# A change to a kernel

A Trainium2 kernel in raw Bass for eight cores. Each change is traced through the code before it is run; then its result is given, and at the end why.

## The inputs

From the reference program:

~~~python
kernel_name = 'mk_hybrid_d1_jaxref_r4_1b2991'
~~~

The reference program's inputs, by name, type and shape, before any split over the cores:

~~~text
L0_attn_a_x: float32 [2, 1024, 1024]
L0_attn_a_w_attn: float32 [3072, 1024]
L0_attn_a_w_proj: float32 [1024, 1024]
L0_attn_a_adapter_wte: float32 [10, 1024]
L0_attn_a_gating: float32 [1]
L0_attn_b_Wqk_w: float32 [256, 1024]
L0_attn_b_Wqk_b: float32 [256]
L0_attn_b_Wv_w: float32 [128, 1024]
L0_attn_b_Wv_b: float32 [128]
L0_attn_b_Wo_w: float32 [1024, 128]
L0_attn_b_Wo_b: float32 [1024]
L0_ffn_W_base: float32 [1024, 1024]
L0_ffn_b_base: float32 [1024]
L0_ffn_W_router: float32 [8, 1024]
L0_ffn_b_router: float32 [8]
L0_ffn_lora_A: float32 [8, 1024, 16]
L0_ffn_lora_B: float32 [8, 16, 1024]
~~~

## The kernel

This version passes the check below. Parts that the changes do not touch are left out, as marked.

~~~python
from contextlib import ExitStack
import concourse.bass as bass
from concourse import mybir
F32 = mybir.dt.float32
I32 = mybir.dt.int32
F32R = mybir.dt.float32r
BF16 = mybir.dt.bfloat16
ALU = mybir.AluOpType
ACT = mybir.ActivationFunctionType
AX = mybir.AxisListType
P = 128
NCORES = 8
BATCHES = 2
SHARE = NCORES // BATCHES
T = 1024
C = 1024
TT = T // P
CC = C // P
HALF = 512
OWN = T // SHARE
OT = OWN // P
NH, HD = 32, 32
G = NH * HD // P
# ... lines 24 to 29 left out
MASKED = -1e30
# ... lines 31 to 38 left out
JOBS = 11
Q0, Q1, K0, K1, KEYS_VALUES, V0, V1, SCORES0, SCORES1, TURN0, TURN1 = range(JOBS)
class Heads:
    def __init__(self):
        order = ((0, 1), (7, 1), (1, 1), (6, 1), (2, 1), (5, 1), (3, 1), (4, 1), (0, 0), (3, 0), (1, 0), (2, 0))
        self.main = [(t, max(t * P, h * HALF), (h + 1) * HALF) for t, h in order]
        order = ((2, 0), (4, 1), (5, 1), (6, 0), (7, 0), (7, 1), (6, 1), (3, 0), (1, 0), (4, 0), (0, 0), (5, 0))
        self.max = [(t, h * HALF, min((h + 1) * HALF, (t + 1) * P), t if h == 0 else 4 + t) for t, h in order]
        self.n = len(self.main)
        self.items = self.n + 1
        self.slots = 4 * self.n
# ... lines 50 to 56 stand in the diff
def build_program(nc, x_in, w_qkv, w_proj, adapter, gating, rope_cos, rope_sin, w_base, b_base, w_lora_in,
                  b_router, w_lora_out, wb_qkv, bb_qkv, wb_out, bb_out, own_share, own_rows, out):
    with ExitStack() as ctx:
        top = nc.sbuf_usable_end
        class Region:
            def __init__(self, start):
                self.at = start
            def __call__(self, name, shape, dtype):
# ... lines 65 to 67 left out
                t = nc.alloc_sbuf_tensor_at(name, shape, dtype, offset=self.at)
                self.at += (n + 31) // 32 * 32
                assert self.at <= top, (name, self.at, top)
                return t
            def split(self, name, shape):
                return [self(f"{name}_{s}", shape, F32R) for s in ("hi", "lo")]
        def sem(name):
            return ctx.enter_context(nc.semaphore(name))
        def scratch(name, shape):
            return nc.dram_tensor(name, shape, F32, kind="Internal").ap()
        def raw(ap):
            return ap.bitcast(F32)
# ... lines 80 to 86 stand in the diff
        gate = keep("gate", [P, 1], F32)
        b_rout = keep("b_rout", [P, NE], F32)
        b_qkv = keep("b_qkv", [P, 3], F32)
        share = keep("share", [P, SHARE], F32)
        rows = keep("rows", [P, OT], I32)
        xt = keep.split("xt", [P, CC, T])
        dense = Region(keep.at)
        X = dense("X", [P, TT, C], F32)
        over_w = dense.at
# ... lines 96 to 99 left out
        over_sp = Region(dense.at)
# ... lines 101 to 103 left out
        at_lb_raw = dense.at
        over_raw = Region(dense.at)
# ... lines 106 to 127 left out
        phl = att.split("prob", [P, HA.ring, HALF])
# ... lines 129 to 131 left out
        rot = att("rot", [P, T], F32)
        over_tables = att.at
        assert over_tables == over_w
        cos = att("cos", [P, T], F32)
        sin = att("sin", [P, T], F32)
        wq = [att.split(f"wq{p}", [P, CC, P]) for p in range(3)]
        wq_raw = att("wq_raw", [P, CC, P], F32)
        assert att.at == over_w + (2 * T + 7 * CC * P) * 4
        qst = att("qst", [98, 4, T], F32R)
        kst = att("kst", [98, 4, T], F32R)
# ... lines 142 to 150 left out
        src = [att.split(f"src{p}", [P, T]) for p in "qk"]
        turn = att("turn", [P, T], F32)
# ... lines 153 to 201 left out
        def aux(g, job):
# ... lines 203 to 209 left out
        c_set = sem("c_set")
        c_in, at_in, at_hi, at_lo = sem("c_in"), sem("at_in"), sem("at_hi"), sem("at_lo")
        akv_mm, akv_out, akv_tr = sem("akv_mm"), sem("akv_out"), sem("akv_tr")
# ... lines 213 to 220 left out
        class AttentionSems:
            def __init__(self, n):
                self.max_ready, self.max_used = sem(f"{n}max_ready"), sem(f"{n}max_used")
                self.m_ready, self.mh_done = sem(f"{n}m_ready"), sem(f"{n}mh_done")
                self.st_ready, self.exp_done = sem(f"{n}st_ready"), sem(f"{n}exp_done")
# ... lines 226 to 232 stand in the diff
                self.v_hi, self.v_lo, self.fill = sem(f"{n}v_hi"), sem(f"{n}v_lo"), sem(f"{n}fill")
                self.aug_in = [sem(f"{n}aug_in{i}") for i in range(2)]
                self.stk_in = [sem(f"{n}stk_in{i}") for i in range(4)]
        a_vt_in, y_added = sem("a_vt_in"), sem("y_added")
        SA = AttentionSems("a_")
# ... lines 238 to 250 left out
        turned, sin_done, cos_done, rope_done = sem("turned"), sem("sin_done"), sem("cos_done"), sem("rope_done")
# ... lines 252 to 260 left out
        class DenseSems:
            def __init__(self, n, parts):
                self.w_in = [sem(f"{n}w_in{i}") for i in range(parts)]
                self.w_hi, self.w_lo = sem(f"{n}w_hi"), sem(f"{n}w_lo")
# ... lines 265 to 277 left out
        def dve_norm_statistics(dve, i, t):
# ... lines 279 to 285 left out
            dve.tensor_scalar(rs[:, 0, t:t + 1], mv[:, t, 1:2], EPS, None, ALU.add).then_inc(ln_stat, 1)
        def dve_norm_scale(dve, i, t):
# ... lines 288 to 292 left out
            dve.scalar_tensor_tensor(out=tmp, in0=inv, scalar=inv, in1=var, op0=ALU.mult,
                                     op1=ALU.mult).then_inc(ln_scale, 1)
            dve.wait_ge(ln_scale, n + 2)
            dve.tensor_scalar(tmp, tmp, -0.5, 1.5, ALU.mult, ALU.add).then_inc(ln_scale, 1)
            dve.wait_ge(ln_scale, n + 3)
            dve.tensor_tensor(inv, inv, tmp, ALU.mult).then_inc(ln_scale, 1)
            dve.wait_ge(ln_scale, n + 4)
            if i == 0:
                dve.scalar_tensor_tensor(out=tmp, in0=mv[:, t, 0:1], scalar=-1.0, in1=inv, op0=ALU.mult,
                                         op1=ALU.mult).then_inc(ln_shift, 1)
# ... lines 303 to 305 left out
            dve.tensor_scalar(xn[:, t % 2, :], norm_from(i, t), mv[:, t, 0:1], inv,
                              ALU.subtract, ALU.mult).then_inc(ln_xn, 1)
        def dve_norm_lo(dve, i, t, alone):
            dve.wait_ge(ln_hi, TT * i + t + 1)
            dve.tensor_tensor(norm_to(i, 1, t), norm_bank(t, alone), raw(norm_to(i, 0, t)), ALU.subtract).then_inc(ln_lo, 1)
# ... lines 311 to 346 left out
        def sp_load_x(sp, source, parts=range(4)):
# ... lines 348 to 351 left out
        def sp_start(sp):
# ... lines 353 to 355 left out
            sp.dma_start(cos[:], rope_cos).then_inc(tab_in, 16)
# ... lines 357 to 360 left out
            sp.dma_start(share[:], own_share.broadcast_to([P, SHARE])).then_inc(c_in, 16)
            sp.dma_start(rows[:], own_rows).then_inc(c_in, 16)
            sp_a_weights(sp, 0, 1)
            sp_a_weights(sp, 0, 2)
# ... lines 365 to 382 stand in the diff
            for part in range(3):
                pool_a_weights_lo(pool, 0, part)
        def act_start(act):
            for t in range(TT + 2):
                act_norm_step(act, 0, t, alone=True)
                if t in FIRST_WEIGHTS_AT:
                    act_a_weights_hi(act, 0, FIRST_WEIGHTS_AT[t])
# ... lines 390 to 396 stand in the diff
                    dve.wait_ge(x_ld[t // 2], 16)
                dve_norm_step(dve, 0, t, alone=True)
# ... lines 399 to 405 stand in the diff
                pe_norm_step(pe, 0, t, alone=True)
                if t in EARLY_AT:
                    n = EARLY_AT.index(t)
                    if n == 0:
                        pe.wait_ge(ln_lo, TT // 2)
                    for o, a, x, start, stop in early_products[n * per_step:(n + 1) * per_step]:
                        if (n * per_step) % (3 * CC) == 0 and start:
                            pe.wait_ge(SA.w_lo, n * per_step // (3 * CC) + 1)
# ... lines 414 to 427 left out
        def pe_max(pe, g, v, first=False, last=False):
# ... lines 429 to 444 left out
            diag = k1 == (qt + 1) * P
            bank = max_bank(n)
            mm = pe.matmul(bank[:, 0:k1 - k0], qst[0:96, j % 4, qt * P:(qt + 1) * P], kst[0:96, j % 4, k0:k1],
                           start=True, stop=True)
            if diag:
                mm = pe.matmul(bank[:, k1 - k0 - P:k1 - k0], ident16[:], mask_max[:], start=False, stop=True,
                               skip_group_check=True)
            mm.then_inc(SA.max_ready, 1)
        def dve_max(dve, g, v, first=False, last=False):
# ... lines 454 to 457 left out
            if i == 1 and not (first and v == 1):
# ... lines 459 to 462 left out
                bank = max_bank(n)[0:TT, 0:P]
                dve.tensor_scalar(m_row[0][:, h % 2, :], bank, -1.0, None, ALU.mult).then_inc(SA.mh_done, 1)
                dve.wait_ge(SA.mh_done, hb + h + 1)
                dve.scalar_tensor_tensor(out=m_row[1][:, h % 2, :], in0=bank, scalar=-1.0,
                                         in1=raw(m_row[0][:, h % 2, :]), op0=ALU.mult,
                                         op1=ALU.subtract).then_inc(SA.max_used, 1)
# ... lines 469 to 475 left out
            if i == HA.n - 1:
                lo, n2 = 4, 4
                dve.wait_ge(SA.max_used, HA.items * hb + n + 1)
                dve.tensor_tensor(m_part[:, j % 2, lo:lo + n2], m_part[:, j % 2, lo:lo + n2],
                                  m_part[:, j % 2, 8:8 + n2], ALU.max).then_inc(SA.m_ready, 1)
        def sp_max_rows(sp, g, h, last=False):
            sp.wait_ge(SA.max_used, HA.items * (4 * g) + turn_index(h + 1, last) + 1)
            for s in range(2):
                sp.dma_start(raw(qst[96 + s:97 + s, h % 4, :]), raw(m_row[s][:, h % 2, :])).then_inc(SA.aug_in[h % 2], 16)
        def sp_stack(sp, g, h, first=False, parts=(0, 1)):
            rows = slice(h * HD, (h + 1) * HD)
            sp.wait_ge(SA.src_lo, rope_count(g, 2 * parts[-1] + 1))
            if not first:
                sp.wait_ge(SA.pv_done, HA.slots * (g - 1) + HA.n * (h + 1))
            for part in parts:
                stack, order = ((qst, (0, 1, 0)), (kst, (0, 0, 1)))[part]
                for i, s in enumerate(order):
                    sp.dma_start(raw(stack[32 * i:32 * i + HD, h, :]),
                                 raw(src[part][s][rows, :])).then_inc(SA.stk_in[h], 16)
        def pe_scores(pe, g, k, first=False):
            j, c = divmod(k, HA.n)
            u = HA.slots * (g) + k
            if c == 0:
                pe.wait_ge(SA.aug_in[j % 2], 32 * (2 * g + j // 2 + 1))
# ... lines 500 to 512 stand in the diff
            scores = main_bank(u)[:, 0:q1 - q0]
            act.wait_ge(SA.st_ready, u + 1)
            act.activation(scores, scores, ACT.Exp, scale=SCALE_A).then_inc(SA.exp_done, 1)
        def act_hi(act, g, k):
            kt, q0, q1 = HA.main[k % HA.n]
            u = HA.slots * g + k
            act.wait_ge(SA.exp_done, u + 1)
            if u >= HA.ring:
                act.wait_ge(SA.pv_done, u - HA.ring + 1)
            act.copy(phl[0][:, u % HA.ring, 0:q1 - q0], main_bank(u)[:, 0:q1 - q0]).then_inc(SA.hi_done, 1)
        def dve_lo(dve, g, k):
            kt, q0, q1 = HA.main[k % HA.n]
            u = HA.slots * g + k
# ... lines 526 to 531 stand in the diff
            if k < 0:
                g, k = g - 1, k + HA.slots
            j, c = divmod(k, HA.n)
# ... lines 535 to 541 stand in the diff
                pe.wait_ge(SA.y_in, y_index(g, j, half))
            for s in range(2):
                mm = pe.matmul(y_bank_a[:, q0 - half * HALF:q1 - half * HALF], vst[:, kt, value_slot(g, j), :],
                               phl[s][:, u % HA.ring, 0:q1 - q0], start=(kt == 0 and s == 0),
                               stop=True, skip_group_check=True)
# ... lines 547 to 549 left out
        def act_y(act, g, j, half):
            n = y_index(g, j, half)
            act.wait_ge(SA.pv_done, HA.slots * g + HA.n * j + HA.last[half] + 1)
# ... lines 553 to 555 left out
        def sp_y(sp, g, j, half):
            n = y_index(g, j, half)
            sp.wait_ge(SA.y_in, n + 1)
            if g and j == 0 and half == 1:
                sp.wait_ge(y_mul, g)
            heads, cols, at = slice(32 * j, 32 * j + 32), slice(half * HALF, (half + 1) * HALF), 32 * j + 16 * half
            sp.dma_start(y[heads, cols], y_out[0:32, n % 2, :]).then_inc(SA.y_rows[n % 2], 16)
            sp.dma_start(y_low[heads, cols], y_out[32:64, n % 2, :]).then_inc(SA.y_rows[n % 2], 16)
            sp.dma_start(d_col[at:at + 16, :], y_out[64:65, n % 2, :]).then_inc(SA.y_rows[n % 2], 16)
        def result_at(g, k):
            if k >= 0 and k in HA.result:
                return g, *HA.result[k]
            if g and k + HA.slots in HA.result:
                return g - 1, *HA.result[k + HA.slots]
# ... lines 570 to 578 left out
        PROJECT_AT = {Q0: range(41, 48), Q1: range(0, 7), K0: range(7, 14), K1: range(14, 21), V0: range(25, 30), V1: range(30, 35)}
        KEYS_VALUES_AT, TURN_KEYS_AT = range(21, 25), 26
        SCORES_AT, TURN_V_AT = (36, 37), (38, 39)
        COPY_OUT_AT = {0: Q0, 7: Q1, 14: K0, 21: K1, 30: V0, 35: V1}
        ADAPTER_EVICT, ADAPTER_OUT_AT = 25, (37, 38)
# ... lines 584 to 591 stand in the diff
        def proj_count(g, job):
            part = (Q0, Q1, K0, K1, V0, V1).index(job)
            return (part + 2) // 2 if g == 0 else 6 * g - 3 + part + 1
        def job_bank(g, job):
            return banks[:, 7, :] if (g, job) == (1, Q0) else aux(g, job)
        def pe_job(pe, g, job):
            part, half = {Q0: (0, 0), Q1: (0, 1), K0: (1, 0), K1: (1, 1), V0: (2, 0), V1: (2, 1)}[job]
            pe.wait_ge(SA.w_lo, 3 * g + part + 1)
            if (g, job) == (1, Q0):
                pe.wait_ge(a_vt_in, 2)
            elif part == 0:
                pe.wait_ge(SA.v_lo, 2 * (g - 1) + half + 1)
            elif part == 1:
                pe.wait_ge(SA.raw_in, rope_count(g, half))
            elif half == 0:
# ... lines 607 to 610 left out
            for c in range(CC):
                for a, x in PRODUCTS:
                    yield (job_bank(g, job), wq[part][a][:, c, :], xt[x][:, c, half * HALF:(half + 1) * HALF],
                           c == 0 and (a, x) == (0, 0), c == CC - 1 and (a, x) == PRODUCTS[-1])
        def pe_job_step(pe, products, slots, k):
            at, n = slots.index(k), len(slots)
            for _ in range(PROJECTION * at // n, PROJECTION * (at + 1) // n):
                o, a, x, start, stop = next(products)
                mm = pe.matmul(o, a, x, start=start, stop=stop)
                if stop:
                    mm.then_inc(SA.proj_done, 1)
        def pe_a_adapter(pe, g, half):
            pe.wait_ge(ak_in, g + 1)
            pe.wait_ge(SA.src_lo, rope_count(g, half) if g else 1)
# ... lines 625 to 629 left out
        def pe_a_adapter_keys_values(pe, g, step, steps):
# ... lines 631 to 637 left out
            for part, c in [divmod(i, CC) for i in range(step * n, (step + 1) * n)]:
# ... lines 639 to 641 left out
                if c == CC - 1:
                    mm.then_inc(akv_mm, 1)
        def act_a_adapter_keys_values(act, g):
            out = aux(g, KEYS_VALUES)
            act.wait_ge(akv_mm, 2 * g + 2)
# ... lines 647 to 656 left out
        def dve_a_adapter_keys_values(dve, g):
            dve.wait_ge(akv_tr, g + 1)
            dve.tensor_tensor(v_cur[:, 1, :], aux(g, KEYS_VALUES)[0:AK, P:2 * P], raw(v_cur[:, 0, :]),
                              ALU.subtract).then_inc(av_lo, 1)
# ... lines 661 to 671 left out
        def sp_a_adapter_values(sp, g):
            sp.wait_ge(av_lo, g + 1)
            sp.dma_start(av_dram[:, :, g * P:(g + 1) * P].rearrange("s k c -> k s c"), raw(v_cur[:])).then_inc(av_out, 16)
        def pe_a_values(pe, g, half):
            pe.wait_ge(a_vt_in, 2 * g + half + 1)
            pe.wait_ge(asc_in, 2 * g + half + 1)
            for t in range(TT // 2):
                cols = slice(half * HALF + t * P, half * HALF + (t + 1) * P)
                mm = pe.transpose(aux(g, TURN0 + half)[:, t * P:(t + 1) * P], vt[:, cols], ident[:])
            mm.then_inc(SA.aux, 1)
        def value_runs(g, half):
            first = value_slot(g, 0)
            n = min(4, VSLOTS - first)
            turned = aux(g, TURN0 + half).rearrange("p (t j d) -> p t j d", t=TT // 2, d=HD)
# ... lines 686 to 690 left out
        def act_a_values(act, g, half):
            act.wait_ge(SA.aux, 2 * g + half + 1)
            if g:
                act.wait_ge(SA.pv_done, HA.slots * (g - 1) + 3 * HA.n)
# ... lines 695 to 702 left out
        def act_a_copy_out(act, g, job):
            act.wait_ge(SA.proj_done, proj_count(g, job))
# ... lines 705 to 712 left out
            act.wait_ge(SA.src_lo, rope_count(g, job) - 2)
            half = job % 2
            act.copy(turn[:, half * HALF:(half + 1) * HALF], job_bank(g, job)).then_inc(SA.raw_in, 1)
        def act_a_adapter_out(act, g, half):
            act.wait_ge(asc_ready, 2 * g + half + 1)
            act.wait_ge(SA.src_lo, rope_count(g, 3))
            cols = slice(half * HALF, (half + 1) * HALF)
            act.copy(turn[0:4 * AK, cols], aux(g, SCORES0 + half)[0:4 * AK]).then_inc(asc_in, 1)
        def act_a_rope_hi(act, g, i):
            p, cols = i // 2, slice(i % 2 * HALF, (i % 2 + 1) * HALF)
            act.wait_ge(rope_done, rope_count(g, i))
            act.wait_ge(SA.stk_in[3], 96 * g)
            act.copy(src[p][0][:, cols], turn[:, cols]).then_inc(SA.src_hi, 1)
        def dve_a_rope(dve, g, i):
            n, cols = rope_count(g, i), slice(i % 2 * HALF, (i % 2 + 1) * HALF)
            dve.wait_ge(SA.raw_in, n)
            dve.wait_ge(rope_done, n - 2)
            dve.stream_shuffle(rot[:, cols], turn[:, cols], [(i + HD // 2) % HD for i in range(HD)]).then_inc(turned, 1)
            dve.wait_ge(turned, n)
            dve.tensor_tensor(rot[:, cols], rot[:, cols], sin[:, cols], ALU.mult).then_inc(sin_done, 1)
        def first_room(p):
            return slice(p * HALF, (p + 1) * HALF)
        def act_first_copy(act, p, half):
            if half:
                act.wait_ge(SA.proj_done, p + 1)
# ... lines 738 to 742 left out
        def act_first_hi(act, p, half):
            if half:
                act.wait_ge(rope_done, p + 1)
            else:
                act.wait_ge(early_dve, 4 * p + 4)
            act.copy(src[p][0][:, half * HALF:(half + 1) * HALF],
                     turn[:, first_room(p)]).then_inc(SA.src_hi if half else early_act, 1)
        def dve_first_rope(dve, p, half):
            copied = (SA.raw_in if half else early_act, p + 1)
            steps = [(early_dve, 4 * p + i) for i in range(1, 5)]
            if half:
                steps = [(later, p + 1) for later in (turned, cos_done, sin_done, rope_done)]
            x, x_turned, cols = turn[:, first_room(p)], rot[:, first_room(p)], slice(half * HALF, (half + 1) * HALF)
            dve.wait_ge(*copied)
            dve.stream_shuffle(x_turned, x, [(i + HD // 2) % HD for i in range(HD)]).then_inc(steps[0][0], 1)
            dve.wait_ge(*steps[0])
            dve.tensor_tensor(x, x, cos[:, cols], ALU.mult).then_inc(steps[1][0], 1)
            dve.tensor_tensor(x_turned, x_turned, sin[:, cols], ALU.mult).then_inc(steps[2][0], 1)
            dve.wait_ge(*steps[1])
            dve.wait_ge(*steps[2])
            dve.tensor_tensor(x, x, x_turned, ALU.add).then_inc(steps[3][0], 1)
        def dve_first_lo(dve, p, half):
            cols = slice(half * HALF, (half + 1) * HALF)
# ... lines 766 to 780 stand in the diff
                sp.wait_ge(SA.w_lo, n)
            sp.dma_start(wq_raw[:], w_qkv[g, p]).then_inc(SA.w_in, 16)
        def act_a_weights_hi(act, g, p):
            act.wait_ge(SA.w_in, 16 * (3 * g + p) + 16)
            act.copy(wq[p][0][:], wq_raw[:]).then_inc(SA.w_hi, 1)
# ... lines 786 to 801 stand in the diff
            sp.dma_start(rd_dram[g], r_col[:]).then_inc(rd_out, 16)
            sp.wait_ge(rd_out, 16 * n + 16)
            if last:
                sp.wait_ge(yt_out, 16 * n)
# ... lines 806 to 814 left out
        def a_result_add(eng, g):
            wait_y_rows(eng, g)
            eng.tensor_tensor(y[:], y[:], y_low[:], ALU.add).then_inc(y_added, 1)
        def a_result(eng, g):
            eng.wait_ge(rden_in, 64 * g + 64)
            eng.wait_ge(y_added, g + 1)
            eng.tensor_tensor(rden[:], y[:], rden[:], ALU.mult).then_inc(y_mul, 1)
# ... lines 822 to 825 left out
        def sp_a_adapter_store(sp, g):
            sp.wait_ge(asc_in, 2 * g + 2)
            sp.dma_start(asc_dram[4 * AK * g:4 * AK * (g + 1), :], turn[0:4 * AK, :]).then_inc(asc_out, 16)
# ... lines 829 to 856 left out
        def act_a_group(act, g, first, more):
            for k in range(HA.slots):
# ... lines 859 to 864 left out
                if more:
# ... lines 866 to 871 left out
                    if k in ADAPTER_OUT_AT:
                        act_a_adapter_out(act, g + 1, ADAPTER_OUT_AT.index(k))
                    if k in VALUES_AT:
                        act_a_values(act, g + 1, VALUES_AT.index(k))
                else:
                    act_adapter(act, k)
        def dve_a_group(dve, g, first, more):
            for k in range(HA.slots):
                dve_max(dve, g, k + HA.lead, first, last=not more)
# ... lines 881 to 883 left out
                if more:
                    if k in ROPE_DVE_AT:
                        dve_a_rope(dve, g + 1, ROPE_DVE_AT.index(k))
                    if k == ADAPTER_KEYS_DVE:
                        dve_a_adapter_keys_values(dve, g + 1)
                    if k in VALUES_AT:
                        dve_a_values(dve, g + 1, VALUES_AT.index(k))
                else:
# ... lines 892 to 914 stand in the diff
                    sp_adapter(sp, k)
                if k in WEIGHTS and more >= 2:
                    sp_a_weights(sp, g + 2, WEIGHTS.index(k))
                if k == STACKS[3]:
                    sp_stack(sp, g, 3, first)
                result = result_at(g, k - 1)
                if result:
                    sp_y(sp, *result)
                if k == DENOMINATORS and not first:
                    sp_a_result_denominators(sp, g - 1)
                if k == STORE and not first:
                    sp_a_result_store(sp, g - 1)
                if k in STACKS[:3] and more:
                    sp_stack(sp, g + 1, STACKS.index(k))
                if (k + 5) % HA.n == 0 and ((k + 5) // HA.n < 4 or more):
                    sp_max_rows(sp, g, (k + 5) // HA.n, last=not more)
                if k == ADAPTER_STORE and more:
# ... lines 932 to 955 left out
        def pe_a(pe):
            pe.wait_ge(ln_lo, TT * (1))
            for p in range(3):
                if p == 2:
                    pe.wait_ge(SA.w_lo, p + 1)
                for o, a, x, start, stop in pe_project(wq[p], halves=(1,) if p < 2 else (0, 1), out=FIRST_BANKS[p]):
                    mm = pe.matmul(o, a, x, start=start, stop=stop)
                mm.then_inc(SA.proj_done, 1)
            pe.wait_ge(at_lo, 1)
            pe.wait_ge(SA.fill, 2)
# ... lines 966 to 981 left out
        def act_a(act):
# ... lines 983 to 990 left out
            act.wait_ge(SA.proj_done, 3)
            for half in range(2):
                cols = slice(half * HALF, (half + 1) * HALF)
                act.copy(vt[:, cols], FIRST_BANKS[2][:, cols]).then_inc(a_vt_in, 1)
# ... lines 995 to 1001 left out
            act.wait_ge(SA.st_ready, HA.slots * G)
# ... lines 1003 to 1006 left out
        def dve_a(dve):
# ... lines 1008 to 1030 left out
            dve.tensor_tensor(xt[1][:, G - 1, :], y_sum[:, G - 1, :], raw(xt[0][:, G - 1, :]),
                              ALU.subtract).then_inc(ad_lo_last, 1)
# ... lines 1033 to 1045 left out
        def sp_adapter(sp, k):
            if k == 0:
                sp.wait_ge(SA.proj_done, proj_count(G - 1, V1))
# ... lines 1049 to 1052 left out
            if k in (9, 13, 16):
# ... lines 1054 to 1056 left out
                g3 = (9, 13, 16).index(k)
                for j in range(4):
                    r0 = (4 * g3 + j) * AK
                    for s in range(2):
                        sp.dma_start(raw(av[r0:r0 + AK, s, g3::3, HD * j:HD * j + HD]),
                                     v[:, s, g3::3, j, :]).then_inc(av_in, 16)
            if k == 20:
                sp.wait_ge(yt_out, 16 * (G - 1))
                for g in range(G - 1):
                    sp.dma_start(y_sum[:, g, :], yt_dram[g]).then_inc(ad_yin, 16)
            if k == 32:
                sp.wait_ge(rope_done, rope_count(G - 1, 3))
                sp_dense_weights(sp, Dense("proj"), 0, first=True)
        def sp_adapter_last(sp):
            sp_y(sp, G - 1, 3, 0)
            sp_a_result_denominators(sp, G - 1, last=True)
            sp.wait_ge(SA.pv_done, HA.slots * G)
            sp_load_x(sp, x_in.rearrange("(t p) c -> p t c", p=P), (0, 1))
            sp.wait_ge(y_mul, G)
            sp_load_x(sp, x_in.rearrange("(t p) c -> p t c", p=P), (2, 3))
        def pe_adapter(pe, k):
            t = ad_tile(k)
# ... lines 1079 to 1113 left out
        def dve_adapter(dve, k):
            t = ad_tile(k, AD_MAX)
            if t is not None:
# ... lines 1117 to 1123 left out
                dve.tensor_tensor(e, scores, peak.unsqueeze(2).broadcast_to([P, NH, AK]), ALU.subtract).then_inc(ad_sub, 1)
            t = ad_tile(k, AD_SUM)
            if t is not None:
                e, total, inv = a_e[:, t % 2, :, :], *(a_s[:, t % 2, i, :] for i in (1, 2))
                dve.wait_ge(ad_exp, t + 1)
                dve.tensor_reduce(total, e, AX.X, ALU.add).then_inc(ad_sum, 1)
# ... lines 1130 to 1132 left out
                dve.scalar_tensor_tensor(out=e, in0=e, scalar=gate[:, 0:1], in1=inv.unsqueeze(2).broadcast_to([P, NH, AK]),
                                         op0=ALU.mult, op1=ALU.mult).then_inc(ad_p, 1)
# ... lines 1135 to 1145 left out
        def dve_adapter_y(dve, g, attended):
            dve.wait_ge(ad_mm, g + 1)
            dve.tensor_tensor(y_sum[:, g, :], av_banks(g), attended, ALU.add).then_inc(ad_y, 1)
# ... lines 1149 to 1175 left out
        def pool_adapter_zero(pool):
            for j in range(4):
                pool.wait_ge(SA.stk_in[j], 96 * G)
            pool.wait_ge(asc_out, 16 * G)
            pool.memset(raw(av[:]), 0.0).then_inc(av_zero, 1)
        def pool_adapter(pool, k):
            g = av_group(k, 3)
            if g is not None and g < G - 1:
                pool.wait_ge(ad_hi, g + 1)
                pool.tensor_tensor(xt[1][:, g, :], y_sum[:, g, :], raw(xt[0][:, g, :]), ALU.subtract).then_inc(ad_lo, 1)
        class Dense:
# ... lines 1187 to 1194 left out
            def bank(self, i):
# ... lines 1196 to 1207 left out
        def sp_dense_weights(sp, d, o, first=False):
            for q in range(d.parts):
                if not first:
                    sp.wait_ge(SD.w_lo, d.parts * (d.load_index(o) - 1) + q + 1)
                sp.dma_start(d.chunks(q), d.dram[o, :, 2 * q:2 * q + 2, :]).then_inc(SD.w_in[q], 16)
        def act_dense_weights(act, d, o, parts=range(4)):
            for q in parts:
                at_load = d.load_index(o)
                act.wait_ge(SD.w_in[q], 16 * at_load + 16)
# ... lines 1217 to 1221 left out
                act.copy(d.chunks(q, 0), d.chunks(q)).then_inc(SD.w_hi, 1)
        def dense_weights_lo(eng, d, o, parts=range(4)):
            for q in parts:
                eng.wait_ge(SD.w_hi, d.parts * d.load_index(o) + q + 1)
                eng.tensor_tensor(d.chunks(q, 1), d.chunks(q), raw(d.chunks(q, 0)), ALU.subtract).then_inc(SD.w_lo, 1)
# ... lines 1227 to 1233 left out
        def sp_ffn(sp):
            sp_dense_weights(sp, FFN, 0)
            sp_dense_weights(sp, FFN, 1)
            sp.wait_ge(SD.w_lo, 4 * (FFN.load_index(1) + 1))
# ... lines 1238 to 1243 left out
        def pool_ffn(pool):
            pool.wait_ge(f_in[2], 16)
            for t in range(TT):
                pool.wait_ge(ln_xn, TT + t + 1)
                pool.tensor_tensor(X[:, t, :], X[:, t, :], bias_row[:], ALU.add).then_inc(f_bias, 1)
# ... lines 1249 to 1254 left out
        def lora_lo(eng, i):
            (hi, lo), source = lora_weights[i]
            eng.wait_ge(f_hi, i + 1)
            eng.tensor_tensor(lo, source, raw(hi), ALU.subtract).then_inc(f_lo, 1)
# ... lines 1259 to 1289 left out
        def dve_routing(dve, f, tiles, z_bank):
            step = [0]
            def done(ins):
                step[0] += 1
                ins.then_inc(f_dve, 1)
                dve.wait_ge(f_dve, F_DVE * f + step[0])
# ... lines 1296 to 1333 left out
        def dve_weighted(dve, f, n, weights_bank):
            dve.wait_ge(f_wt, f + 1)
            dve.wait_ge(f_hsb, f + 1)
            dve.tensor_tensor(h_sb[:, 0:n], weights_bank, h_sb[:, 0:n], ALU.mult).then_inc(f_hw, 1)
            dve.wait_ge(f_hwhi, f + 1)
            dve.tensor_tensor(hw[1][:, 0:n], h_sb[:, 0:n], raw(hw[0][:, 0:n]), ALU.subtract).then_inc(f_hwlo, 1)
        def dve_dense(dve, d):
            n = 2 * TT
            for i in range(n):
# ... lines 1343 to 1347 left out
                for m in d.finished(i):
# ... lines 1349 to 1356 left out
                    dve.tensor_tensor(x, d.bank(m), x, ALU.add).then_inc(SD.added, 1)
# ... lines 1358 to 1366 left out
        def pe_lora_in(pe, f, x_t, n, first_bank):
            for bank, cols in lora_banks(first_bank, n, "logits"):
                pe.wait_ge(ln_lo, TT * (2 * f + 1) + cols.stop // P)
                for c in range(CC):
                    pe.matmul(bank[0:2 * NE], lg[:, c, :], x_t[0][:, c, cols], start=c == 0, stop=False, skip_group_check=True)
                    mm = pe.matmul(bank[0:NE], lg[:, c, 0:NE], x_t[1][:, c, cols], start=False, stop=c == CC - 1,
                                   skip_group_check=True)
# ... lines 1374 to 1399 left out
        def pe_dense(pe, d):
            n = 2 * TT
            for i in range(n):
# ... lines 1403 to 1409 left out
                if not d.ffn and i == 0:
                    pe.wait_ge(SA.lo_done, HA.slots * G)
                    for early in range(RING):
                        if early == 3:
                            pe.wait_ge(SA.y_in, 8 * G)
                        for c in range(CC - 1):
                            if early == 0 and c % 2 == 0:
                                pe.wait_ge(SD.w_lo, c // 2 + 1)
# ... lines 1418 to 1421 left out
                for q in range(d.parts):
                    if t == 0:
                        pe.wait_ge(SD.w_lo, d.parts * d.load_index(o) + q + 1)
# ... lines 1425 to 1472 left out
        def sp_b(sp):
            def stacks(pr):
                for head in (2 * pr, 2 * pr + 1):
                    rows_h = slice(head * HDB, (head + 1) * HDB)
                    for stack, source, order in ((k_stk, k_src, (0, 0, 1)), (q_stk, q_src, (0, 1, 0))):
                        for i, s in enumerate(order):
                            r0 = 64 * (head % 2) + i * HDB
                            sp.dma_start(raw(stack[r0:r0 + HDB, pr, :]), raw(source[s][rows_h, :])).then_inc(b_stk[pr], 16)
            def weights(q):
                if q >= 2:
                    sp.wait_ge(own_w_lo, q - 1)
                sp.dma_start(w0_raw[:, q % 2], w_base[0, :, 2 * q:2 * q + 2, :]).then_inc(SD.w_in[q], 16)
# ... lines 1485 to 1497 left out
        def pool_b(pool):
            pool.wait_ge(b_w_lo, 3)
            pool.memset(raw(v_stat[:]), 0.0).then_inc(b_v_0, 1)
# ... lines 1501 to 1506 left out
            for t in range(OT):
                pool.tensor_tensor(x_own[:, t, :], x_own[:, t, :], bo_row[:], ALU.add).then_inc(o_bias, 1)
# ... lines 1509 to 1626 left out
        def pe_b(pe):
# ... lines 1628 to 1639 left out
            for u in range(UNITS):
# ... lines 1641 to 1643 left out
                for h in range(2):
                    if u:
                        pe.wait_ge(b_lo, 2 * (u - 1) + h + 1)
                    for k in range(TT // 2):
                        kt = h * TT // 2 + k
# ... lines 1649 to 1845 left out
~~~

## The check

Each version is built for the chip and then run in the instruction-level simulator with its race detector on. The run must end, and the outputs must be finite and agree with the reference within bounds. A version can fail by a data race, a semaphore race, a deadlock, NaN or inf, wrong values, a read of memory that it has not written, or a refusal by the build. The simulator fills memory that was never written with NaN and refuses most reads of bytes that still belong to an earlier tile.

## Change 1, to the kernel above

~~~diff
--- before.py
+++ after.py
@@ -50,7 +50,7 @@
         self.lead = self.n + 6
         self.banks = 3
         self.ring = 4
-        self.lag = 2
+        self.lag = 3
         self.last = [max(i for i, c in enumerate(self.main) if c[1] // HALF == h) for h in range(2)]
         self.result = {self.n * j + self.last[h] + self.lag + 1: (j, h) for j in range(4) for h in (1, 0)}
 HA = Heads()
@@ -80,7 +80,6 @@
         keep = Region((nc.sbuf_base + 31) // 32 * 32)
         ident = keep("ident", [P, P], F32)
         ident16 = keep("ident16", [P, P], BF16)
-        mask_main = keep("mask_main", [P, P], BF16)
         mask_max = keep("mask_max", [P, P], BF16)
         at_raw = keep("at_raw", [P, CC, AK], F32)
         at = keep.split("at", [P, CC, AK])
@@ -226,7 +225,7 @@
                 self.hi_done, self.lo_done = sem(f"{n}hi_done"), sem(f"{n}lo_done")
                 self.pv_done, self.y_in = sem(f"{n}pv_done"), sem(f"{n}y_in")
                 self.y_rows = [sem(f"{n}y_rows{i}") for i in range(2)]
-                self.aux = sem(f"{n}aux")
+                self.aux, self.masked = sem(f"{n}aux"), sem(f"{n}masked")
                 self.w_in, self.w_hi, self.w_lo = sem(f"{n}w_in"), sem(f"{n}w_hi"), sem(f"{n}w_lo")
                 self.proj_done, self.raw_in = sem(f"{n}proj_done"), sem(f"{n}raw_in")
                 self.src_hi, self.src_lo = sem(f"{n}src_hi"), sem(f"{n}src_lo")
@@ -365,18 +364,15 @@
             sp.wait_ge(c_in, 80)
         def pool_start(pool):
             pool.memset(ident[:], 0.0).then_inc(c_set, 1)
-            pool.memset(mask_main[:], 0.0).then_inc(c_set, 1)
             pool.memset(mask_max[:], 0.0).then_inc(c_set, 1)
             pool.memset(raw(ak_cur[:]), 0.0).then_inc(c_set, 1)
-            pool.wait_ge(c_set, 4)
+            pool.wait_ge(c_set, 3)
             row_minus_column = dict(base=0, pattern=[[-1, P]], channel_multiplier=1)
             pool.affine_select(out=ident[:], in_=ident[:], compare_op=ALU.not_equal, fill=1.0,
                                **row_minus_column).then_inc(c_set, 1)
-            pool.affine_select(out=mask_main[:], in_=mask_main[:], compare_op=ALU.is_ge, fill=MASKED,
-                               base=0, pattern=[[1, P]], channel_multiplier=-1).then_inc(c_set, 1)
             pool.affine_select(out=mask_max[:], in_=mask_max[:], compare_op=ALU.is_ge, fill=MASKED,
                                **row_minus_column).then_inc(c_set, 1)
-            pool.wait_ge(c_set, 7)
+            pool.wait_ge(c_set, 5)
             pool.memset(raw(kst[96:98, :, :]), 1.0).then_inc(SA.fill, 1)
             pool.wait_ge(SA.fill, 1)
             pool.memset(raw(vst[:, :, :, 2 * HD:VROW]), 1.0).then_inc(SA.fill, 1)
@@ -390,7 +386,7 @@
             act.wait_ge(at_in, 16)
             act.copy(at[0][:], at_raw[:]).then_inc(at_hi, 1)
         def dve_start(dve):
-            dve.wait_ge(c_set, 7)
+            dve.wait_ge(c_set, 5)
             dve.tensor_copy(ident16[:], ident[:])
             for t in range(TT + 2):
                 if t < TT:
@@ -399,7 +395,7 @@
             dve.wait_ge(at_hi, 1)
             dve.tensor_tensor(at[1][:], at_raw[:], raw(at[0][:]), ALU.subtract).then_inc(at_lo, 1)
         def pe_start(pe):
-            pe.wait_ge(c_set, 7)
+            pe.wait_ge(c_set, 5)
             early_products = [mm for part in range(2) for mm in pe_project(wq[part], halves=(0,), out=FIRST_BANKS[part])]
             per_step = len(early_products) // len(EARLY_AT)
             for t in range(TT + 2):
@@ -500,13 +496,9 @@
             if u >= HA.banks:
                 pe.wait_ge(SA.lo_done, u - HA.banks + 1)
             kt, q0, q1 = HA.main[c]
-            diag = q0 == kt * P
             bank = main_bank(u)
-            mm = pe.matmul(bank[:, 0:q1 - q0], kst[:, j % 4, kt * P:(kt + 1) * P], qst[:, j % 4, q0:q1],
-                           start=True, stop=True)
-            if diag:
-                mm = pe.matmul(bank[:, 0:P], ident16[:], mask_main[:], start=False, stop=True, skip_group_check=True)
-            mm.then_inc(SA.st_ready, 1)
+            pe.matmul(bank[:, 0:q1 - q0], kst[:, j % 4, kt * P:(kt + 1) * P], qst[:, j % 4, q0:q1],
+                      start=True, stop=True).then_inc(SA.st_ready, 1)
         def act_exp(act, g, k):
             kt, q0, q1 = HA.main[k % HA.n]
             u = HA.slots * g + k
@@ -526,6 +518,20 @@
             dve.wait_ge(SA.hi_done, u + 1)
             dve.tensor_tensor(phl[1][:, u % HA.ring, 0:q1 - q0], main_bank(u)[:, 0:q1 - q0],
                               raw(phl[0][:, u % HA.ring, 0:q1 - q0]), ALU.subtract).then_inc(SA.lo_done, 1)
+        def masks_before(k):
+            return sum(HA.main[i % HA.n][0] * P == HA.main[i % HA.n][1] for i in range(k))
+        MASKS = masks_before(HA.slots)
+        def pool_mask(pool, g, k):
+            kt, q0, q1 = HA.main[k % HA.n]
+            u = HA.slots * g + k
+            if q0 != kt * P:
+                return
+            pool.wait_ge(SA.lo_done, u + 1)
+            for s in range(2):
+                diagonal = phl[s][:, u % HA.ring, 0:P]
+                last = pool.affine_select(out=diagonal, in_=raw(diagonal), compare_op=ALU.is_ge, fill=0.0,
+                                          base=0, pattern=[[1, P]], channel_multiplier=-1)
+            last.then_inc(SA.masked, 1)
         def value_slot(g, j):
             return (4 * g + j) % VSLOTS
         def pe_pv(pe, g, k):
@@ -535,7 +541,10 @@
             kt, q0, q1 = HA.main[c]
             half = q0 // HALF
             u = HA.slots * g + k
-            pe.wait_ge(SA.lo_done, u + 1)
+            if q0 == kt * P:
+                pe.wait_ge(SA.masked, MASKS * g + masks_before(k + 1))
+            else:
+                pe.wait_ge(SA.lo_done, u + 1)
             if k == 0:
                 pe.wait_ge(SA.v_lo, 2 * g + 2)
             if kt == 0 and y_index(g, j, half):
@@ -584,8 +593,11 @@
         ROPE_DVE_AT, ROPE_HI_AT = (1, 8, 15, 22), (4, 11, 18, 25)
         ADAPTER_KEYS_DVE, VALUES_AT = 27, (39, 40)
         RECIPROCALS = 6
-        WEIGHTS, STACKS = (16, 30, 36), (27, 29, 39, 1)
-        DENOMINATORS, STORE, ADAPTER_STORE = 4, 14, 41
+        ROPE_POOL_AT = ((2, 4, 6), (9, 11, 13), (16, 18, 20), (23, 25, 27))
+        ADAPTER_ZERO, RESULT_ADD, RESULT = 6, 8, 14
+        WEIGHTS_POOL_AT = ((21, 22, 24), (33, 34, 35), (42, 43, 44))
+        WEIGHTS, STACKS = (16, 27, 37), (27, 29, 39, 1)
+        DENOMINATORS, STORE, ADAPTER_STORE = 4, 18, 41
         PROJECTION = 3 * CC
         def rope_count(g, i):
             return (i + 1) // 2 if g == 0 else 4 * g - 2 + i + 1
@@ -766,15 +778,19 @@
             dve.wait_ge(*((SA.src_hi, p + 1) if half else (early_act, 3 + p)))
             dve.tensor_tensor(src[p][1][:, cols], turn[:, first_room(p)], raw(src[p][0][:, cols]),
                               ALU.subtract).then_inc(SA.src_lo if half else early_dve, 1)
-        def pool_a_rope(pool, g, i):
+        def pool_a_rope(pool, g, i, step):
             n, p, cols = rope_count(g, i), i // 2, slice(i % 2 * HALF, (i % 2 + 1) * HALF)
-            pool.wait_ge(turned, n)
-            pool.tensor_tensor(turn[:, cols], turn[:, cols], cos[:, cols], ALU.mult).then_inc(cos_done, 1)
-            pool.wait_ge(cos_done, n)
-            pool.wait_ge(sin_done, n)
-            pool.tensor_tensor(turn[:, cols], turn[:, cols], rot[:, cols], ALU.add).then_inc(rope_done, 1)
-            pool.wait_ge(SA.src_hi, n)
-            pool.tensor_tensor(src[p][1][:, cols], turn[:, cols], raw(src[p][0][:, cols]), ALU.subtract).then_inc(SA.src_lo, 1)
+            if step == 0:
+                pool.wait_ge(turned, n)
+                pool.tensor_tensor(turn[:, cols], turn[:, cols], cos[:, cols], ALU.mult).then_inc(cos_done, 1)
+            elif step == 1:
+                pool.wait_ge(cos_done, n)
+                pool.wait_ge(sin_done, n)
+                pool.tensor_tensor(turn[:, cols], turn[:, cols], rot[:, cols], ALU.add).then_inc(rope_done, 1)
+            else:
+                pool.wait_ge(SA.src_hi, n)
+                pool.tensor_tensor(src[p][1][:, cols], turn[:, cols], raw(src[p][0][:, cols]),
+                                   ALU.subtract).then_inc(SA.src_lo, 1)
         def sp_a_weights(sp, g, p, first=False):
             n = 3 * g + p
             if not first:
@@ -786,16 +802,22 @@
         def pool_a_weights_lo(pool, g, p):
             pool.wait_ge(SA.w_hi, 3 * g + p + 1)
             pool.tensor_tensor(wq[p][1][:], wq_raw[:], raw(wq[p][0][:]), ALU.subtract).then_inc(SA.w_lo, 1)
-        def pool_a_weights(pool, g, p, first=False):
+        def pool_a_weights(pool, g, p, steps=range(3)):
             n = 3 * g + p
-            pool.wait_ge(SA.w_in, 16 * n + 16)
-            if not first:
-                pool.wait_ge(SA.proj_done, proj_count(g - 1, (Q1, K1, V1)[p]))
-                if p:
-                    pool.wait_ge(akv_mm, 2 * (g - 1) + p)
-            pool.tensor_copy(wq[p][0][:], wq_raw[:]).then_inc(SA.w_hi, 1)
-            pool.wait_ge(SA.w_hi, n + 1)
-            pool.tensor_tensor(wq[p][1][:], wq_raw[:], raw(wq[p][0][:]), ALU.subtract).then_inc(SA.w_lo, 1)
+            for step in steps:
+                if step == 0:
+                    pool.wait_ge(SA.w_in, 16 * n + 16)
+                    pool.wait_ge(SA.proj_done, proj_count(g - 1, (Q1, K1, V1)[p]))
+                    if p:
+                        pool.wait_ge(akv_mm, 2 * (g - 1) + p)
+                    pool.tensor_copy(wq[p][0][:], wq_raw[:]).then_inc(SA.w_hi, 1)
+                    continue
+                if step == 1:
+                    pool.wait_ge(SA.w_hi, n + 1)
+                cols = slice((step - 1) * CC // 2, step * CC // 2)
+                lo = pool.tensor_tensor(wq[p][1][:, cols], wq_raw[:, cols], raw(wq[p][0][:, cols]), ALU.subtract)
+                if step == 2:
+                    lo.then_inc(SA.w_lo, 1)
         def sp_a_result_denominators(sp, g, last=False):
             n = g
             sp.wait_ge(r_done, n + 1)
@@ -892,23 +914,28 @@
                     dve_adapter(dve, k)
         def pool_a_group(pool, g, first, more):
             if not more:
-                a_result_add(pool, g - 1)
-                a_result(pool, g - 1)
-                pool_adapter_zero(pool)
                 for k in range(HA.slots):
+                    pool_mask(pool, g, k)
+                    if k == ADAPTER_ZERO:
+                        pool_adapter_zero(pool)
+                    if k == RESULT_ADD:
+                        a_result_add(pool, g - 1)
+                    if k == RESULT:
+                        a_result(pool, g - 1)
                     pool_adapter(pool, k)
                 return
-            pool_a_rope(pool, g + 1, 0)
-            if not first:
-                a_result_add(pool, g - 1)
-            pool_a_rope(pool, g + 1, 1)
-            if not first:
-                a_result(pool, g - 1)
-            for i in (2, 3):
-                pool_a_rope(pool, g + 1, i)
-            for p in range(3):
-                if more >= 2:
-                    pool_a_weights(pool, g + 2, p)
+            for k in range(HA.slots):
+                pool_mask(pool, g, k)
+                for i, at in enumerate(ROPE_POOL_AT):
+                    if k in at:
+                        pool_a_rope(pool, g + 1, i, at.index(k))
+                if k == RESULT_ADD and not first:
+                    a_result_add(pool, g - 1)
+                if k == RESULT and not first:
+                    a_result(pool, g - 1)
+                for p, at in enumerate(WEIGHTS_POOL_AT):
+                    if k in at and more >= 2:
+                        pool_a_weights(pool, g + 2, p, (at.index(k),))
         def sp_a_group(sp, g, first, more):
             for k in range(HA.slots):
                 if not more:
~~~

### Trace

1. The hunks, in order.
   - `lag` goes from 2 to 3, which moves every key of `HA.result`.
   - `mask_main` is dropped from SBUF, and semaphore `masked` is added.
   - `pool_start` has one memset and one select fewer. `c_set` waits become 3 and 5, also in `dve_start` and `pe_start`.
   - `pe_scores` loses the mask matmul.
   - `masks_before`, `MASKS` and `pool_mask` are new: in-place selects on `phl`.
   - `pe_pv` waits on `masked` for diagonal tiles.
   - Schedule constants change: `ROPE_POOL_AT`, `ADAPTER_ZERO`, `RESULT_ADD`, `RESULT`, `WEIGHTS_POOL_AT`, `WEIGHTS`, and `STORE` 14 to 18.
   - `pool_a_rope` and `pool_a_weights` are cut into steps, and `pool_a_group` becomes a slot loop.

2. `c_set`. The memsets are `ident`, `mask_max` and `ak_cur`, so 3 increments meet `pool.wait_ge(c_set, 3)`. Two `affine_select` calls make 5, the value that Pool, DVE and PE wait for. The counts agree. The `keep` region shrinks by 256 B per partition, and `over_tables == over_w` compares two addresses that move together.

3. Which tiles are diagonal? `HA.main` gives (t, q0): (0,512), (7,896), (1,512), (6,768), (2,512), (5,640), (3,512), (4,512), (0,0), (3,384), (1,128), (2,256). Equality `q0 == kt * P` holds at c = 1, 3, 5, 7, 8, 9, 10, 11, which is 8 a head, so `MASKS` = 32. For c = 1 in group 0 the PV wait is `masks_before(2)` = 1, the first increment. For the last slot, k = 47 gives 32 in group 0 and 256 in group 7. Pool issues one increment per diagonal tile in the same slot order. These counts close.

4. Are the mask's values right? Score tiles have keys on partitions and queries on the free axis. `pattern=[[1, P]]` with `channel_multiplier=-1` gives query minus key, and `is_ge` keeps query ≥ key. The old additive mask used the same pattern, so the same triangle is kept. Unmasked future scores now pass through `Exp` with only the causal maximum subtracted. The select replaces their results by 0.0; a non-finite intermediate would need a very large score difference, which the printed lines cannot show. The operands are in SBUF, which Pool may reach.

5. Does anything race on `phl`? The DVE write increments `lo_done`, and `pool_mask` waits for `u + 1`. `lo_done` itself follows `hi_done`, so both halves are written. PE waits on `masked`. The ring slot is reused only after `act.wait_ge(SA.pv_done, u - HA.ring + 1)`. Only the s = 1 select increments. The Trainium skill says each Q7 core starts the next Pool instruction after finishing its share of the current one, and that completion needs all cores; both selects use the same partition split, so the second completion covers the first.

6. Can `lag` = 3 stall against `ring` = 4? ACT's hi for u = 8 needs PV for u = 4 done. With a lag of 3 that PV belongs to about slot 7, before slot 8. PE's score wait is `lo_done` at u − 2. No cycle arises from these waits, though the PE loop itself is left out.

7. Can Pool's interleaving stall? Rope 1 at slot 9 needs `turned` from DVE slot 8, which needs ACT's copy at slot 7, which needs Q1's products ending at PE slot 6. At slot 4 rope step 1 precedes ACT's `ROPE_HI_AT` 4, and slot 4 is not diagonal. At slot 11, which is diagonal, ACT's rope-hi uses `rope_done` from Pool step 1, issued after mask 11. That mask needs hi 11; the order of hi against rope-hi inside ACT's slot lies in left-out lines. In the last group `ADAPTER_ZERO` = 6 waits for stacks sent by SP at slot 1. These order forward as far as printed.

8. Weights and store. Pool part 0 at slots 21, 22, 24 follows its SP load at slot 16; part 1 at 33 follows 27; part 2 at 42 follows 37. SP's load of part p+1 waits for `w_lo` of part p: 24 before 27, and 35 before 37. The two column halves are 0:4 and 4:8, with the increment on the second. `RESULT` = 14 comes before `STORE` = 18. All in forward order.

9. Now the keys of `HA.result`. `last[1]` is 7 (tile (4,1)) and `last[0]` is 11. The key is `12 * j + last[h] + lag + 1`. With the old lag, j = 3 gave 46 for half 1 and 50 for half 0. With lag 3 these are 47 and 51.

10. Who consumes these keys on SP? `sp_a_group` runs `for k in range(HA.slots)`, so k = 0..47, and calls `result_at(g, k - 1)`, whose argument runs −1..46. Previously key 46 was met at k = 47 within its own group. Now key 47 is not met in its own group. In a following group, k = 0 passes −1: `g and k + HA.slots in HA.result` finds 47 and returns `g - 1, 3, 1`. Key 51 is found at argument 3, so k = 4, just before the `DENOMINATORS` test in that slot. Groups 0 to 6 are therefore served.

11. Is group 7 served? No group follows it. The drain is `sp_adapter_last`, which opens with `sp_y(sp, G - 1, 3, 0)` and then goes directly to `sp_a_result_denominators(sp, G - 1, last=True)`. Only half 0 is sent. Could left-out lines send half 1? Lines unchanged by the diff also ran with lag 2, where the loop already sent (7,3,1) at k = 47; an unconditional extra send there would have been a duplicate. The printed lines give no other sender, so `sp_y(7, 3, 1)` is lost.

12. What follows? Each `sp_y` adds 48 to one `y_rows[n % 2]`: three DMAs of 16. Group 7 has eight results, and one of the two semaphores ends 48 short. SP then waits `sp.wait_ge(r_done, n + 1)` with n = 7. The reciprocals behind `r_done` need `d_col` from all eight sends, and `a_result_add` calls `wait_y_rows`; both bodies are left out, but the rows are counted only through `y_rows`. The wait for the full count cannot be met, and SP is blocked before reloading `X`, so nothing later supplies the send. If those waits did not count that parity, old rows would be consumed and the values would be wrong instead.

13. Weighing. The mask move, its counts and the split Pool steps hold where printed. The lost send for group 7, head 3, half 1 is independent of schedule: keys reach 47 while SP's argument stops at 46. The forecast is a hang at the final denominators, with wrong values as the lesser alternative.

Verdict before the run: it deadlocks (chance of passing: 6 in 100).

### Result

The version deadlocked.

~~~text
DeadlockException: Deadlock detected!
simulate(): machine quiescent with 44 timeline(s) still parked — deadlock:
  core 0 I-13615: parked on SemWait { wait: SyncWait { sync_type: semaphore, id: 236, ant_name: Some("d_w_lo"), wait_mode: sem_ge_imm, wait_value: Some(3), wait_reg: None }, receive_overhead_ns: 29 }
  core 0 I-13633: 
~~~

## Trying a fix

Step 11 found the lost `sp_y` for group 7. The cut message names only a `d_w_lo` wait for 3, likely PE at `c = 4` in `pe_dense`, downstream of that stall. The drain must send half 1 first; the changed `lag` set this off.

~~~diff
--- before.py
+++ after.py
@@ -1096,4 +1096,5 @@
                 sp_dense_weights(sp, Dense("proj"), 0, first=True)
         def sp_adapter_last(sp):
+            sp_y(sp, G - 1, 3, 1)
             sp_y(sp, G - 1, 3, 0)
             sp_a_result_denominators(sp, G - 1, last=True)
~~~

The added send supplies the missing 48 increments, in result order and before the last denominators. ACT meets key 47 inside its own loop, so `y_in` should already cover this result. Groups 0 to 6 keep their sends through argument -1. No space or semaphore is added. The remaining risk is that the stall hid a race in the new Pool order or a value fault, or that left-out drain lines still assume the old lag. Chance of passing: 77 in 100.

The patched version passed the check.

The run confirms that the send of head 3, half 1 of group 7 was missing and that no second fault showed behind it; the patched version was not run on a chip. The patch cures the fault and gives up no part of the change. The run does not show which engine held the `d_w_lo` wait: the try guessed PE. Its reading of ACT's loop and of the drain's lag also leaned on left-out lines.

## Why change 1 failed

The deciding rule comes from the code: a wait needs its increments, and a result looked up by slot is sent only if its key lies in a range that some loop or drain visits. Before the change the key was 36 + 7 + 2 + 1 = 46, the last argument that SP's loop reaches, so the loop itself sent this result.

A chip would be harmed too, since the Trainium skill, in its page on debugging hangs, lists unsatisfiable semaphore waits among the causes; a chip was not run.

The trace in hindsight. The forecast was right. Steps 9 to 11 decided it, and the 8 diagonal tiles a head, `MASKS` = 32, the 256 at the end and the keys 47 and 51 recount correctly.

Step 12 placed the stall at SP's denominators through left-out bodies. The printed message shows another wait, so that exact stop stays likely rather than shown. Step 11 inferred that no hidden line sends half 1; the patched version, which adds that send and passes, supports it.

Steps 6 and 7 leaned on left-out PE and ACT lines. For the simulated inputs and schedule, the pass settles the doubts about masking after `Exp` in step 4 and about slot order in step 7.

To carry over. When a pipeline lag that feeds a slot-keyed schedule grows, recompute the last keys against the loop's final index, and check that the drain after the last group sends every entry that spills over.
